# A change to a kernel

A Trainium2 kernel in raw Bass. Each change is traced through the code before it is run; then its result is given, and at the end why.

## The inputs

The reference program's inputs, by name, type and shape:

~~~text
x: float32 [3125, 128]
src: int32 [103125]
dst: int32 [103125]
edge_type_200: int32 [103125]
edge_weight: float32 [103125]
L0_gnn_W_self: float32 [128, 128]
L0_gnn_b_self: float32 [128]
L0_gnn_W_nb: float32 [128, 128]
L0_gnn_b_nb: float32 [128]
L0_gnn_gamma: float32 [128]
L0_gnn_beta: float32 [128]
L1_gnn_mlp_w1: float32 [256, 64]
L1_gnn_mlp_b1: float32 [64]
L1_gnn_mlp_w2: float32 [64, 1]
L1_gnn_mlp_b2: float32 [1]
L1_gnn_conv_w: float32 [128, 128]
L1_gnn_conv_b: float32 [128]
L2_gnn_rel_emb: float32 [200, 128]
L2_gnn_W_lin: float32 [128, 128]
L2_gnn_W_attn: float32 [1, 128]
~~~

## The kernel

This version passes the check below. Parts that the changes do not touch are left out, as marked.

~~~python
from contextlib import ExitStack
import concourse.bass as bass
from concourse import mybir
F32 = mybir.dt.float32
BF16 = mybir.dt.bfloat16
I32 = mybir.dt.int32
ALU = mybir.AluOpType
ACT = mybir.ActivationFunctionType
AX = mybir.AxisListType
P = 128
N = 3125
F = 128
# ... lines 13 to 15 left out
B = (N + P - 1) // P
SLOT = 64
NG = -(-B // 4)
PB = (B + 1) // 2
BE = 2 * PB
CW = 16
CPB = P // CW
NCH = PB * CPB
# ... lines 24 to 33 left out
EPS = 1e-9
BIG = 1e30
def build(nc, x, src, dst, etype, eweight, w_self, b_self, w_nb, b_nb, gamma, beta,
          w1, b1, w2, b2, conv_w, conv_b, rel, w_lin_t, w_attn, out):
    ctx = ExitStack()
    with ctx:
        def sb(name, shape, dt=F32):
            return ctx.enter_context(nc.sbuf_tensor(name, shape, dt))
        def sem(name):
            return ctx.enter_context(nc.semaphore(name))
        X = sb("X", [P, B, F])
        Hn = sb("Hn", [P, B, F])
        TB = sb("TB", [P, B, F])
        AGG = sb("AGG", [P, BE, F])
        STR = sb("STR", [P, 2, 2, B, P])
        stream = STR[:].rearrange("p a q h d -> p (a q h d)")
        T1 = stream[:, 0:B * F].rearrange("p (b f) -> p b f", f=F)
        T2 = stream[:, B * F:2 * B * F].rearrange("p (b f) -> p b f", f=F)
        STC = stream[:, 0:B2 * P].bitcast(BF16).rearrange("p (a x d) -> p a x d", a=2, x=B2)
        TB3 = stream[:, B2 * P:B2 * P + 3 * B * F // 2].bitcast(BF16).rearrange("p (b w f) -> p b w f", w=3, f=F)
        inT = stream[:, 2 * B * F:2 * B * F + 4 * 4 * P].rearrange("p (a n) -> p a n", a=4)
        GB = [stream[:, i * SLOT * HID:(i + 1) * SLOT * HID] for i in range(2)]
        SB = [t.bitcast(BF16).rearrange("p (x d) -> p x d", d=P) for t in
              (stream[:, 2 * SLOT * HID:2 * SLOT * HID + B2 * P // 2], TB[:].rearrange("p b f -> p (b f)"))]
        aggf = AGG[:].rearrange("p b f -> p (b f)")
        QB = aggf[:, 0:B * HID].rearrange("p (b f) -> p b f", f=HID)
        BC = [stream[:, i * 1024:(i + 1) * 1024].bitcast(BF16) for i in range(4)]
        srcE = sb("srcE", [P, BE, SLOT], I32)
        typE = sb("typE", [P, BE, SLOT], I32)
        ewE = sb("ewE", [P, BE, SLOT])
        maskE = sb("maskE", [P, BE, SLOT])
        wE = srcE[:].bitcast(F32)
        RV = ewE[:].rearrange("p b s -> p (b s)")
        loT = sb("loT", [P, PB * P], BF16)
        hiT = sb("hiT", [P, PB * P], BF16)
        thT = sb("thT", [P, PB * P], BF16)
        W3 = sb("W3", [P, 3, PB * P], BF16)
        wT = [W3[:, i, :] for i in range(3)]
        mT = sb("mT", [P, PB * P], BF16)
        rT = sb("rT", [P, PB * P])
        LO = [sb(f"LO{i}", [P, P, CW], BF16) for i in range(4)]
        HM = [sb(f"HM{i}", [P, B2, CW], BF16) for i in range(2)]
        HW = [sb(f"HW{i}", [P, 3, B2, CW], BF16) for i in range(2)]
        HH = [HW[i // 2][:, i % 2, 0:B, :] for i in range(4)]
# ... lines 78 to 83 stand in the diff
              (LO[2][:].rearrange("p a b -> p (a b)").bitcast(F32), LO[3][:].rearrange("p a b -> p (a b)").bitcast(F32),
               stream[:, free:free + GT * HID], aggf[:, B * HID:B * HID + GT * HID])]
        LS = [LO[i][:].rearrange("p a b -> p (a b)") for i in range(4)]
        iotaLo = sb("iotaLo", [P, P, CW], BF16)
        iotaHi = sb("iotaHi", [P, B, CW], BF16)
        iotaP = sb("iotaP", [P, 1])
        halfB = sb("halfB", [P, 1])
        slotI = sb("slotI", [P, SLOT])
        ident = sb("ident", [P, P])
        upper = sb("upper", [P, P])
        ones = sb("ones", [P, P])
        wself_s = sb("wself_s", [F, F])
        wnb_s = sb("wnb_s", [F, F])
        w1_s = sb("w1_s", [F, 2 * HID])
        conv_s = sb("conv_s", [F, F])
        wlin_s = sb("wlin_s", [F, F])
        bias0 = sb("bias0", [P, 2, F])
        bias1 = sb("bias1", [P, 2 * HID])
# ... lines 102 to 108 left out
        dstS = T2[:, 0:7, :].rearrange("p b f -> p (b f)")[:, 0:HTP].bitcast(I32)
        dnext = AGG[:, 0:7, :].rearrange("p b f -> p (b f)")[:, 0:HT].bitcast(I32)
        ddiff = AGG[:, 7:14, :].rearrange("p b f -> p (b f)")[:, 0:HT]
        dloI = T2[:, 7:14, :].rearrange("p b f -> p (b f)")[:, 0:HTP].bitcast(I32)
        dlo = T1[:, 0:4, :].rearrange("p b f -> p (b f)").bitcast(BF16)[:, 0:HTP]
        dhi = T1[:, 4:8, :].rearrange("p b f -> p (b f)").bitcast(BF16)[:, 0:HTP]
        tmpE = T1[:, 0:13, :].rearrange("p b f -> p (b f)").rearrange("p (b s) -> p b s", s=SLOT)
        tmpI = T2[:, 0:13, :].rearrange("p b f -> p (b f)").bitcast(I32).rearrange("p (b s) -> p b s", s=SLOT)
        bfE = T1[:, 13:20, :].rearrange("p b f -> p (b f)").bitcast(BF16)[:, 0:BE * SLOT].rearrange(
            "p (b s) -> p b s", s=SLOT)
        bfT = T2[:, 13:20, :].rearrange("p b f -> p (b f)").bitcast(BF16)[:, 0:BE * SLOT].rearrange(
            "p (b s) -> p b s", s=SLOT)
        deg = sb("deg", [P, BE])
        tot = sb("tot", [P, B])
        scn = sb("scn", [P, B])
        rowf = sb("rowf", [P, B])
        rowI = sb("rowI", [P, B], I32)
        c1 = sb("c1", [P, BE])
        c2 = sb("c2", [P, BE])
        c3 = sb("c3", [P, BE])
        c4 = sb("c4", [P, BE])
        flagI = sb("flagI", [1, 1], I32)
# ... lines 131 to 136 stand in the diff
        idxA = sb("idxA", [P, GC, GT], I32)
        idxS = [sb(f"idxS{i}", [P, GT], I32) for i in range(4)]
        idxB = [sb(f"idxB{i}", [P, 1], I32) for i in range(2)]
        ZW = EP * HID // P // GT
        zrow = stream[:, 2 * B * F:2 * B * F + ZW]
        zero_l = sb("zero_l", [1, P], BF16)[:]
        zero_r = sb("zero_r", [1, B], BF16)[:]
        bank = [ctx.enter_context(nc.psum_tensor(f"bank{i}", [P, 512], F32)) for i in range(8)]
        gsrc, gdst, gtyp = (t[:].bitcast(I32)[:, 0:ST] for t in (loT, hiT, thT))
        gdstF, gwF, gew = (t.bitcast(F32)[:, 0:ST] for t in (wT[0], wT[2], mT[:]))
        gadj = wT[1].bitcast(I32)[:, 0:ST]
        LOf = [LO[i][:].rearrange("p a b -> p (a b)").bitcast(F32) for i in range(4)]
        gA, gB, gM, gMx = (LOf[0][:, i * P:(i + 1) * P] for i in range(4))
        gG, gO = LOf[1][:, 0:AW], LOf[1][:, AW:2 * AW]
        gPQ = LOf[1][:, 2 * AW:2 * AW + 2 * HID]
        gLow = LOf[2][:, 0:P]
        gc = LOf[2][:, P:P + 16]
        gi = LOf[2][:, P + 16:P + 20].bitcast(I32)
        zeros = stream[:, 0:AR * AW // P]
# ... lines 156 to 171 left out
        dve_step = sem("dve_step")
# ... lines 173 to 182 left out
        typ_rows = sem("typ_rows")
# ... lines 184 to 186 left out
        lo_ready = sem("lo_ready")
        lo_stored = sem("lo_stored")
# ... lines 189 to 218 left out
        bc_got = [sem(f"bc_got{i}") for i in range(4)]
        bc_hot = sem("bc_hot")
        look_done = sem("look_done")
        look_used = sem("look_used")
# ... lines 223 to 234 left out
        names = ["first"] + [f"wt{i}" for i in range(3)] + [f"pass{i}" for i in range(6)]
# ... lines 236 to 242 left out
        CHUNKS_BEFORE = [0, 2 * NCH, 3 * NCH, None, None]
# ... lines 244 to 251 left out
        def _(sp):
            sp.dma_start(dstS[0:HP, 0:HT], dst[0:E, :].rearrange("(p t) o -> p (t o)", p=HP)).then_inc(dst_loaded, 16)
            sp.dma_start(dnext[0:HP, :], dst[1:E + 1, :].rearrange("(p t) o -> p (t o)", p=HP)).then_inc(dst_loaded, 16)
            sp.dma_start(X[:], x_v).then_inc(x_loaded, 16)
            for t, a in ((wself_s[:], w_self), (wnb_s[:], w_nb), (w1_s[:, 0:HID], w1[0:F, :]),
                         (w1_s[:, HID:2 * HID], w1[F:2 * F, :]), (conv_s[:], conv_w), (wlin_s[:], w_lin_t),
                         (bias0[:, 0, :], b_self.broadcast_to([P, F])), (bias0[:, 1, :], b_nb.broadcast_to([P, F])),
                         (bias1[:, HID:2 * HID], b1.broadcast_to([P, HID])), (biasc[:], conv_b.broadcast_to([P, F])),
                         (gam_s[:], gamma.broadcast_to([P, F])), (bet_s[:], beta.broadcast_to([P, F])),
                         (wat_s[:], w_attn.broadcast_to([P, F])), (w2_s[:], w2.broadcast_to([P, HID])),
                         (b2_s[:], b2.broadcast_to([P, 1])), (rel_s[:, 0, :], rel[0:P, :]),
# ... lines 263 to 265 left out
            sp.dma_start(p_flat.rearrange("(p k n) f -> p k (n f)", p=P, k=GT),
                         zrow[:, None, :].broadcast_to([P, GT, ZW])).then_inc(flat_zeroed, 16)
            sp.dma_start(idxA[:], src[0:EP, 0:1].rearrange("(c p t) o -> p c (t o)", p=P, t=GT)).then_inc(idx_loaded, 16)
            def rows():
                sp.wait_ge(lo_ready, 1)
                sp.dma_start(lo_dram.rearrange("k d e -> d k e"), bfE.rearrange("p (k q) s -> p k (q s)", q=2)).then_inc(lo_stored, 16)
                sp.wait_ge(lo_ready, 2)
                sp.dma_start(tl_dram.rearrange("k d e -> d k e"), bfT.rearrange("p (k q) s -> p k (q s)", q=2)).then_inc(lo_stored, 16)
                sp.wait_ge(p_ready, 1)
                sp.dma_start(p_tab.rearrange("(b p) f -> p b f", p=P), T1[:, :, 0:HID]).then_inc(p_stored, 16)
                flat = p_flat.rearrange("(c p t) f -> c p (t f)", p=P, t=GT)
                def put(c, u, k):
                    sp.wait_ge(p_got[u], k)
                    sp.dma_start(flat[bass.ds(c, 1), :, :].rearrange("c p f -> p (c f)"),
# ... lines 280 to 287 left out
                lod = lo_dram.rearrange("k (c d) e -> (k c) (d e)", d=CW)
                def broadcast(c, u):
                    sp.dma_start(BC[u], lod[bass.ds(c, 1), :].broadcast_to([P, CW * P])).then_inc(bc_got[u], 16)
                for u in range(4):
                    broadcast(u, u)
                with sp.Fori(1, NCH // 4) as i:
# ... lines 294 to 296 left out
                def fetch(g, k, par, first):
                    if not first:
                        sp.wait_ge(spmm_done, k + (g * PB - 1))
                    sp.dma_start(STC[:, par].rearrange("p x d -> p (x d)"),
                                 strips[bass.ds(k, 1)].rearrange("k p n -> p (k n)")).then_inc(strip_got[par], 16)
# ... lines 302 to 314 left out
            def general():
# ... lines 316 to 319 left out
                def sums(g):
# ... lines 321 to 325 left out
                    with nc.allow_non_contiguous_dma(reason="a column of sums"):
                        sp.dma_start(c1[:, 0:B], acc[0:B * P, F:F + 1].rearrange("(b p) f -> p (b f)", p=P)).then_inc(g_sums, 16)
                sums(0)
                sp.wait_ge(p_ready, 1)
                sp.dma_start(p_tab.rearrange("(b p) f -> p b f", p=P), T1[:, :, 0:HID]).then_inc(p_stored, 16)
                sp.dma_start(q_tab.rearrange("(b p) f -> p b f", p=P), T1[:, :, HID:2 * HID]).then_inc(p_stored, 16)
# ... lines 332 to 334 left out
                with nc.allow_non_contiguous_dma(reason="columns of the look-ups"):
                    sp.dma_start(s_tab.rearrange("(b p) o -> p (b o)", p=P), c3[:, 0:B]).then_inc(g_col_set, 16)
# ... lines 337 to 342 left out
            sp.dma_start(out_v, T1).then_inc(out_stored, 16)
            sp.wait_ge(out_stored, 16)
        @block.gpsimd
        def _(pool):
# ... lines 347 to 350 left out
            made_one(pool.iota(T1[:, 8:24, :].rearrange("p b f -> p (b f)").bitcast(I32), [[1, P], [0, CW]], base=0, channel_multiplier=0))
# ... lines 352 to 359 left out
            def rows():
                pool.wait_ge(row_ready, 1)
                for arr, dstt, s in ((src, srcE, src_rows), (eweight, ewE, ew_rows), (etype, typE, typ_rows)):
                    for b in range(B):
                        pool.indirect_dma_start(out=dstt[:, b, :], out_offset=None, in_=arr,
                                                in_offset=bass.IndirectOffsetOnAxis(ap=rowI[:, b:b + 1], axis=0)).then_inc(s, 16)
                pool.wait_ge(idx_loaded, 16)
                pool.wait_ge(p_stored, 16)
                def gather(c, u, k, put):
                    if put is not None:
                        pool.wait_ge(p_put[u], put)
                    pool.tensor_copy(idxS[u][:], idxA[:, bass.ds(c, 1), :].rearrange("p c t -> p (c t)")).then_inc(idx_set, 1)
                    pool.wait_ge(idx_set, k)
                    pool.nop(nofuse=True)
                    for t in range(GT):
                        pool.indirect_dma_start(out=PG[u][:, t, :], out_offset=None, in_=p_tab,
                                                in_offset=bass.IndirectOffsetOnAxis(ap=idxS[u][:, t:t + 1], axis=0)).then_inc(p_got[u], 16)
                def slots(b, par, k, used, puts):
                    if used is not None:
                        pool.wait_ge(blk_used, used)
                    pool.tensor_copy(idxB[par][:], rowI[:, bass.ds(b, 1)]).then_inc(idx_set, 1)
# ... lines 381 to 383 left out
                    pool.nop(nofuse=True)
                    pool.indirect_dma_start(out=GB[par], out_offset=None, in_=p_flat,
                                            in_offset=bass.IndirectOffsetOnAxis(ap=idxB[par][:], axis=0)).then_inc(blk_got[par], 16)
                def four(m, first, last=False):
# ... lines 388 to 390 left out
                    slots(m * 2, 0, k + 3, None if first else m * 2 - 1,
# ... lines 392 to 395 left out
                    slots(m * 2 + 1, 1, k + (5 if last else 6), None if first else m * 2,
# ... lines 397 to 406 left out
            def general():
                def gate():
                    pool.nop(nofuse=True)
                def gather(o, t, i, s):
                    pool.indirect_dma_start(out=o, out_offset=None, in_=t,
                                            in_offset=bass.IndirectOffsetOnAxis(ap=gi[:, i:i + 1], axis=0)).then_inc(s, 16)
                pool.affine_select(out=gLow, in_=ones[:], compare_op=ALU.is_gt, fill=0.0,
                                   base=0, pattern=[[-1, P]], channel_multiplier=1).then_inc(g_low, 1)
                s = tile_sems["first"]
                pool.wait_ge(g_seg_set, 16)
                with pool.Fori(0, ST) as t:
# ... lines 418 to 422 left out
                    pool.indirect_dma_start(out=seg, out_offset=bass.IndirectOffsetOnAxis(ap=gi[:, 1:2], axis=0),
# ... lines 424 to 433 left out
                def add_rows(g):
                    s = tile_sems[f"pass{g}"]
                    pool.wait_ge(g_tab_set, 32 * (g + 1))
                    with pool.Fori(0, ST) as t:
# ... lines 438 to 442 left out
                        pool.indirect_dma_start(out=acc, out_offset=bass.IndirectOffsetOnAxis(ap=gi[:, 1:2], axis=0),
# ... lines 444 to 459 left out
        def _(act):
# ... lines 461 to 466 left out
            def transposed(n):
                for j in range(NG * n):
                    k, w = turned[0], min(4, B - 4 * (j // n)) * P
                    act.wait_ge(tp_ready, k + 1)
                    act.copy(inT[:, k % 4, 0:w], bank[k % 2][:, 0:w]).then_inc(inT_ready, 1)
                    turned[0] += 1
            def save_chunk(k, c, to, c0):
                act.wait_ge(chunk_built, k * CPB + (c0 + c + 1))
                for j in range(2):
                    m = act.copy(to[:, :, c * CW + j * 8:c * CW + j * 8 + 8],
                                 bank[2 * (c % 2) + j][:, 0:8 * B2].rearrange("p (d x) -> p x d", x=B2))
                m.then_inc(chunk_saved, 1)
            def mlp_and_strips():
                tld = tl_dram.rearrange("k (c d) e -> (k c) (d e)", d=CW)
                def broadcast(c, u):
                    act.dma_start(BR[u], tld[bass.ds(c, 1), :].broadcast_to([P, CW * P])).then_inc(br_got[u], 16)
                act.wait_ge(lo_stored, 32)
                for u in range(2):
                    broadcast(u, u)
                def half(k, par, q, stored, gelu=True):
                    if q == 0 and stored is not None:
                        act.wait_ge(strip_put[par], stored)
                    for c in range(4 * q, 4 * q + 4):
                        save_chunk(k, c, SB[par], NCH)
# ... lines 491 to 496 left out
                    if q == 1:
                        act.wait_ge(chunk_saved, k * CPB + (NCH + CPB))
                        act.dma_start(strips[bass.ds(k, 1)].rearrange("k p n -> p (k n)"),
# ... lines 500 to 509 left out
            def one_pass(g):
                c0, k0 = CHUNKS_BEFORE[g], g * PB
                def chunks(k, par, first):
                    for c in range(CPB):
                        if c == 0 and not first:
                            act.wait_ge(spmm_done, k + (k0 - 1))
                        save_chunk(k, c, STR[:, par].rearrange("p q h d -> p (q h) d"), c0)
                def agg(k, par):
                    act.wait_ge(spmm_done, k + (k0 + 1))
                    act.copy(AGG[:, bass.ds(k * 2, 2), :], bank[4 + par][:, 0:2 * F].rearrange("p (q f) -> p q f", q=2)).then_inc(agg_saved, 1)
# ... lines 520 to 536 left out
            column(c2[:, 0:B], c1[:, 0:B], ACT.Sqrt)
            def rows():
                column(wE, wE, ACT.Exp)
                one_pass(0)
                column(c2[:, 0:B], c1[:, 0:B], ACT.Sqrt)
                transposed(2)
                column(c2[:, 0:B], c1[:, 0:B], ACT.Sqrt)
                column(c2[:, 0:B], c1[:, 0:B], ACT.Sqrt)
                column(c2[:, 0:B], c1[:, 0:B], ACT.Sqrt)
# ... lines 546 to 548 left out
                column(c2[:, 0:B], c1[:, 0:B], ACT.Sqrt)
                one_pass(1)
                transposed(1)
                column(c2[:, 0:B], c1[:, 0:B], ACT.Sqrt)
                column(rT[:], rT[:], ACT.Sigmoid)
                one_pass(2)
                transposed(1)
                column(c2[:, 0:B], c1[:, 0:B], ACT.Sqrt)
                column(c2[:, 0:B], c1[:, 0:B], ACT.Sqrt)
                one_pass(3)
                one_pass(4)
            def general():
                root = (c2[:, 0:B], c1[:, 0:B], ACT.Sqrt)
# ... lines 562 to 586 left out
        def _(pe):
            pe.wait_ge(const_made, 6)
            pe.wait_ge(zeros_made, 2)
            pe.matmul(bank[0][:, 0:B], zero_l, zero_r, start=True, stop=False, skip_group_check=True)
            with pe.Fori(0, HTP // CW // 4) as i:
                for u in range(4):
                    pe.wait_ge(hist_full, i * 4 + (u + 1))
                    for t in range(CW):
                        m = pe.matmul(bank[0][:, 0:B], LO[u][0:HP, :, t], HH[u][0:HP, :, t],
                                      start=False, stop=False, skip_group_check=True)
                    m.then_inc(hist_used, 1)
            pe.matmul(bank[0][:, 0:B], zero_l, zero_r, start=False, stop=True, skip_group_check=True).then_inc(hist_done, 1)
            pe.wait_ge(deg_ready, 1)
            pe.matmul(bank[1][:, 0:B], upper[:], deg[:, 0:B], start=True, stop=True)
            pe.matmul(bank[1][:, 32:32 + B], ones[:], deg[:, 0:B], start=True, stop=True).then_inc(prefix_done, 1)
            pe.wait_ge(bad_ready, 1)
            pe.matmul(bank[2][:, 0:1], ones[:], bad[:, 0:1], start=True, stop=True).then_inc(bad_summed, 1)
            turns = [0]
            def turn(t):
# ... lines 606 to 608 left out
                for k in range(PB):
                    m = pe.transpose(bank[k // 4][:, (k % 4) * P:(k % 4 + 1) * P],
# ... lines 611 to 614 left out
            def linear(pairs):
# ... lines 616 to 618 left out
                for j in range(NG * n + 1):
                    if j < NG * n:
# ... lines 621 to 623 left out
                        for i, b in enumerate(range(4 * (j // n), min(4 * (j // n) + 4, B))):
                            m = pe.transpose(bank[k % 2][:, i * P:(i + 1) * P], pairs[j % n][0][:, b, :], ident[:])
                        m.then_inc(tp_ready, 1)
                    if j >= 1:
# ... lines 628 to 634 left out
                        for c in range(min(4, B - 4 * g)):
                            for i in range(n):
                                m = pe.matmul(bank[2 + o % 2][:, c * P:(c + 1) * P],
# ... lines 638 to 642 left out
            def build_chunk(k, c, c0, parts, first):
                pe.wait_ge(hot_full, k * CPB + (c0 + c + 1))
                if not first:
                    pe.wait_ge(chunk_saved, k * CPB + (c0 + c - 1))
                for i in range(CW):
                    for w in range(parts):
                        m = pe.matmul(bank[2 * (c % 2) + i // 8][:, (i % 8) * B2:(i % 8 + 1) * B2],
# ... lines 650 to 652 left out
            def one_pass(g):
                c0, k0, parts = CHUNKS_BEFORE[g], g * PB, 3
                pe.wait_ge(pass_in, g + 1)
                def step(par, q, h):
                    o = bank[4 + par][:, q * F:(q + 1) * F]
# ... lines 658 to 663 left out
                def product(k, par, first, some=range(B2)):
                    if some[0] == 0:
                        pe.wait_ge(chunk_saved, k * CPB + (c0 + CPB))
                        if not first:
# ... lines 668 to 672 left out
                def pair(k, par, first, before, first_sums):
                    for c in range(CPB):
                        build_chunk(k, c, c0, parts, first and c < 2)
                        if before:
                            product(k - 1, 1 - par, first_sums, range(B2 * c // CPB, B2 * (c + 1) // CPB))
                if g >= 3:
                    def hop(k, par, got, first):
                        pe.wait_ge(strip_got[par], got)
                        if not first:
# ... lines 682 to 700 left out
            def rows():
# ... lines 702 to 709 left out
                def strips_and_types(k, first):
                    for c in range(CPB):
                        build_chunk(k, c, NCH, 1, False)
                        pe.wait_ge(br_hot, k * CPB + (c + 1))
                        if c % 4 == 0 and not first:
                            pe.wait_ge(br_taken, k * 2 + (c // 4 - 1))
                        for i in range(CW):
                            o = 2 * (c % 4 * CW + i)
                            for w in range(3):
                                m = pe.matmul(bank[4 + c // 4][:, o:o + 2], BR[c % 2][:, i * P:(i + 1) * P], rtab[:, w, :],
# ... lines 720 to 728 left out
                def look_up(c, u, first):
                    pe.wait_ge(bc_hot, c + 1)
                    if not first:
                        pe.wait_ge(look_used, c - 1)
                    for i in range(CW):
                        for w in range(3):
                            m = pe.matmul(bank[u][:, i * B:(i + 1) * B], LS[u][:, i * P:(i + 1) * P], stab[:, w, :],
                                          start=(w == 0), stop=(w == 2))
                    m.then_inc(look_done, 1)
                for u in range(2):
                    look_up(u, u, True)
                with pe.Fori(1, NCH // 2) as i:
# ... lines 741 to 746 left out
            def general():
                s = tile_sems["first"]
                with pe.Fori(0, ST) as t:
                    pe.wait_ge(s["staged"], t + 1)
                    pe.matmul(bank[0][:, 0:P], gA, ident[:], start=True, stop=True)
                    pe.matmul(bank[1][:, 0:P], gB, ident[:], start=True, stop=True).then_inc(s["row"], 1)
                def add_rows(g):
                    s = tile_sems[f"pass{g}"]
                    with pe.Fori(0, ST) as t:
                        pe.wait_ge(s["staged"], t + 1)
                        pe.matmul(bank[0][:, 0:P], gA, ident[:], start=True, stop=True).then_inc(s["row"], 1)
                        pe.wait_ge(s["scaled"], t + 1)
                        pe.matmul(bank[1][:, 0:AW], gM, gG, start=True, stop=True).then_inc(s["summed"], 1)
# ... lines 760 to 774 left out
        def _(v):
            n = [0, 0]
            def link(ins):
                n[0] += 1
                ins.then_inc(dve_step, 1)
                v.wait_ge(dve_step, n[1] + n[0])
            def tt(o, a, b, op):
                link(v.tensor_tensor(o, a, b, op))
            def ts(o, a, s1, s2, op0, op1=ALU.bypass):
                link(v.tensor_scalar(o, a, s1, s2, op0, op1) if s2 is not None else v.tensor_scalar(o, a, s1, None, op0))
            def red(o, a, op):
                link(v.tensor_reduce(o, a, AX.X, op))
            def bcb(c):
                return c[:, :, None].broadcast_to([P, B, F])
            def row(r):
                return r[:, None, :].broadcast_to([P, B, F])
# ... lines 791 to 794 left out
            def rstd(scale, add):
                n[0] += 1
                v.tensor_scalar(c1[:, 0:B], c1[:, 0:B], scale, add, ALU.mult, ALU.add).then_inc(dve_step, 1)
                v.wait_ge(dve_step, n[1] + n[0])
                v.nop().then_inc(col_ready, 1)
                ask_column()
                link(v.reciprocal(c2[:, 0:B], c2[:, 0:B]))
            def ask(ins):
                link(ins)
                v.nop().then_inc(col_ready, 1)
                ask_column()
            def centred(o, i):
                red(c3[:, 0:B], i, ALU.add)
                ts(c3[:, 0:B], c3[:, 0:B], 1.0 / F, None, ALU.mult)
                tt(o, i, bcb(c3[:, 0:B]), ALU.subtract)
                tt(T2, o, o, ALU.mult)
                red(c1[:, 0:B], T2, ALU.add)
            def norm_in():
                centred(Hn[:], X[:])
                rstd(1.0 / F, LN_EPS)
                link(v.scalar_tensor_tensor(out=Hn[:], in0=Hn[:], scalar=0.0, in1=bcb(c2[:, 0:B]),
# ... lines 816 to 822 left out
            link(v.tensor_copy(iotaLo[:].rearrange("p a b -> p (a b)"), T1[:, 8:24, :].rearrange("p b f -> p (b f)").bitcast(I32)))
            link(v.tensor_copy(slotI[:], slotI[:].bitcast(I32)))
            link(v.tensor_copy(iotaP[:], iotaP[:].bitcast(I32)))
            ts(halfB[:], iotaP[:], float(SLOT), float(B), ALU.is_ge, ALU.mult)
            ts(iotaHi[:], iotaLo[:, 0:B, :], halfB[:, 0:1], None, ALU.add)
# ... lines 828 to 830 left out
            red(bad[0:HP, 1:2], ddiff[0:HP, :], ALU.min)
            ts(bad[0:HP, 0:1], bad[0:HP, 1:2], 0.0, None, ALU.is_lt)
            ts(dloI[0:HP, 0:HT], dstS[0:HP, 0:HT], P - 1, None, ALU.bitwise_and)
            ts(dstS[0:HP, 0:HT], dstS[0:HP, 0:HT], 7, None, ALU.logical_shift_right)
            link(v.tensor_copy(dlo[0:HP, 0:HT], dloI[0:HP, 0:HT]))
            link(v.tensor_copy(dhi[0:HP, 0:HT], dstS[0:HP, 0:HT]))
            def hist(c, u, wait):
                if wait is not None:
                    v.wait_ge(hist_used, wait)
                v.tensor_tensor(LO[u][0:HP], dlo[0:HP, None, bass.ds(c * CW, CW)].broadcast_to([HP, P, CW]),
                                iotaLo[0:HP], ALU.is_equal)
                v.tensor_tensor(HH[u][0:HP], dhi[0:HP, None, bass.ds(c * CW, CW)].broadcast_to([HP, B, CW]),
# ... lines 843 to 845 left out
            with v.Fori(1, HTP // CW // 4) as i:
# ... lines 847 to 850 left out
            v.tensor_copy(deg[:, 0:B], bank[0][:, 0:B]).then_inc(deg_ready, 1)
            v.wait_ge(deg_ready, 1)
            v.wait_ge(prefix_done, 1)
            link(v.tensor_copy(tot[:], bank[1][:, 32:32 + B]))
            link(v.tensor_tensor_scan(scn[:], tot[:], tot[:], 0.0, ALU.add, ALU.bypass))
            tt(scn[:], scn[:], tot[:], ALU.subtract)
            tt(rowf[:], scn[:], bank[1][:, 0:B], ALU.add)
            v.tensor_copy(rowI[:], rowf[:]).then_inc(row_ready, 1)
            red(bad[:, 2:3], deg[:, 0:B], ALU.max)
            ts(bad[:, 2:3], bad[:, 2:3], float(SLOT), None, ALU.is_gt)
            ts(c3[:, 0:B], slotI[:, 0:B], 2.0 * P * GT, float(2 * P * GT - SLOT), ALU.mult, ALU.add)
            tt(c3[:, 0:B], scn[:], c3[:, 0:B], ALU.is_gt)
            red(bad[:, 3:4], c3[:, 0:B], ALU.max)
            tt(bad[:, 2:3], bad[:, 2:3], bad[:, 3:4], ALU.add)
            n[0] += 1
            v.tensor_tensor(bad[:, 0:1], bad[:, 0:1], bad[:, 2:3], ALU.add).then_inc(dve_step, 1)
            v.wait_ge(dve_step, n[0])
            v.nop().then_inc(bad_ready, 1)
            v.wait_ge(bad_summed, 1)
            v.tensor_scalar(flagI[0:1, 0:1], bank[2][0:1, 0:1], 0.0, None, ALU.is_equal).then_inc(flag_ready, 1)
            tt(maskE[:], slotI[:, None, :].broadcast_to([P, BE, SLOT]), deg[:, :, None].broadcast_to([P, BE, SLOT]), ALU.is_lt)
# ... lines 872 to 875 left out
            def turned(fn):
                turns[0] += 1
                v.wait_ge(tout_ready, turns[0])
                for b4 in range(4):
                    w = min(512, PB * P - b4 * 512)
                    fn(slice(b4 * 512, b4 * 512 + w), bank[b4][:, 0:w])
                v.nop().then_inc(tout_used, 1)
            def turn_in():
                v.nop().then_inc(tin_ready, 1)
            def split3(cols, a):
                link(v.tensor_copy(wT[0][:, cols], a))
                tt(rT[:, cols], a, wT[0][:, cols], ALU.subtract)
                link(v.tensor_copy(wT[1][:, cols], rT[:, cols]))
                tt(rT[:, cols], rT[:, cols], wT[1][:, cols], ALU.subtract)
                link(v.tensor_copy(wT[2][:, cols], rT[:, cols]))
            def chunk(k, c, c0, first, weights, parts):
                at = bass.ds(k * P + c * CW, CW)
                u = c % 2
                if not first:
                    v.wait_ge(chunk_built, k * CPB + (c0 + c - 1))
                v.tensor_tensor(HM[u][:], hiT[:, None, at].broadcast_to([P, B2, CW]),
                                iotaLo[:, 0:B2, :], ALU.is_equal).then_inc(dve_step, 1)
                n[0] += 1
                v.tensor_tensor(LO[u][:], loT[:, None, at].broadcast_to([P, P, CW]), iotaLo[:], ALU.is_equal)
                v.wait_ge(dve_step, n[1] + n[0])
                v.tensor_tensor(HW[u][:, 0:parts], HM[u][:, None, :, :].broadcast_to([P, parts, B2, CW]),
                                weights[:, :, None, at].broadcast_to([P, parts, B2, CW]), ALU.mult).then_inc(hot_full, 1)
            def one_pass(g):
                v.nop().then_inc(pass_in, 1)
                if g < 3:
# ... lines 906 to 911 left out
                            chunk(k, c, c0, False, W3[:], 3)
                    n[1] = 0
                    n[0] += NCH - 2 * CPB
                v.wait_ge(agg_saved, (g + 1) * PB)
            outs = [0]
            def linear(o, bias):
                v.nop().then_inc(lin_in, 1)
                for g in range(NG):
                    k, m = outs[0], min(4, B - 4 * g)
                    v.wait_ge(lin_ready, k + 1)
                    got = bank[2 + k % 2][:, 0:m * P].rearrange("p (b f) -> p b f", f=F)
                    if bias is None:
                        i = v.tensor_copy(o[:, 4 * g:4 * g + m, :], got)
                    else:
                        i = v.tensor_tensor(o[:, 4 * g:4 * g + m, :], got, bias[:, None, :].broadcast_to([P, m, F]), ALU.add)
                    i.then_inc(lin_taken, 1)
                    outs[0] += 1
# ... lines 929 to 955 stand in the diff
                tt(X[:], X[:], T1, ALU.add)
            def l1_project():
                norm_in()
                link(v.memset(bias1[:, 0:HID], 0.0))
                linear(T1, bias1[:])
                v.nop().then_inc(p_ready, 1)
            def l1_output():
                tt(A, A, TB[:], ALU.add)
                tt(A, A, bcb(dinv[:]), ALU.mult)
                linear(T1, biasc[:])
                tt(X[:], X[:], T1, ALU.add)
            def l2_columns():
                norm_in()
                tt(T1, Hn[:], row(wat_s[:]), ALU.mult)
                red(c3[:, 0:B], T1, ALU.add)
            def l2_types():
                v.wait_ge(w_loaded, 16 * 17)
                tt(T2[:, 0, :], rel_s[:, 0, :], wat_s[:], ALU.mult)
                red(rcol[:, 0:1], T2[:, 0, :], ALU.add)
                link(v.memset(rcol[:, 1:2], 0.0))
                tt(T2[0:NREL - P, 1, :], rel_s[0:NREL - P, 1, :], wat_s[0:NREL - P, :], ALU.mult)
                red(rcol[0:NREL - P, 1:2], T2[0:NREL - P, 1, :], ALU.add)
# ... lines 978 to 982 left out
            def l2_output():
                linear(T1, None)
                link(v.scalar_tensor_tensor(out=X[:], in0=T1, scalar=0.0, in1=X[:], op0=ALU.max, op1=ALU.add))
            def l3_input():
                norm_in()
                ts(c1[:, 0:B], deg[:, 0:B], 1.0, None, ALU.max)
                v.nop().then_inc(col_ready, 1)
                ask_column()
                link(v.reciprocal(c2[:, 0:B], c2[:, 0:B]))
                ts(c3[:, 0:B], deg[:, 0:B], 1.0, None, ALU.min)
                tt(dis[:], c2[:, 0:B], c3[:, 0:B], ALU.mult)
                tt(TB[:], Hn[:], bcb(dis[:]), ALU.mult)
# ... lines 995 to 999 left out
            def l3_middle():
                tt(A, A, bcb(dis[:]), ALU.mult)
                tt(Hn[:], Hn[:], A, ALU.add)
                tt(TB[:], A, bcb(dis[:]), ALU.mult)
            def l3_output():
                tt(A, A, bcb(dis[:]), ALU.mult)
                tt(Hn[:], Hn[:], A, ALU.add)
                link(v.scalar_tensor_tensor(out=T1, in0=Hn[:], scalar=1.0 / 3.0, in1=X[:], op0=ALU.mult, op1=ALU.add))
                v.nop().then_inc(final_ready, 1)
            def rows():
                v.wait_ge(src_rows, 16 * B)
                link(v.memset(srcE[:, B:BE, :], 0))
                ts(tmpI, srcE[:], P - 1, None, ALU.bitwise_and)
                link(v.tensor_copy(tmpE, tmpI))
                turn_in()
                link(v.tensor_copy(bfE, tmpI))
                v.nop().then_inc(lo_ready, 1)
                turned(lambda c, a: link(v.tensor_copy(loT[:, c], a)))
                ts(tmpI, srcE[:], 7, None, ALU.logical_shift_right)
                link(v.tensor_copy(tmpE, tmpI))
                turn_in()
# ... lines 1021 to 1032 stand in the diff
                tt(wE, ewE[:], maskE[:], ALU.mult)
                tt(wE, wE, tmpE, ALU.add)
                red(c1[:], wE, ALU.max)
                ask(v.tensor_tensor(wE, wE, c1[:, :, None].broadcast_to([P, BE, SLOT]), ALU.subtract))
# ... lines 1037 to 1051 stand in the diff
                link(v.tensor_copy(QB, T1[:, :, HID:2 * HID]))
                v.nop().then_inc(q_saved, 1)
                v.wait_ge(p_stored, 16)
                link(v.memset(wE, 0.0))
                def slots(par):
                    return GB[par].rearrange("p (s f) -> p s f", f=HID)
                def half(k, q, got, first):
                    for c in range(4 * q, 4 * q + 4):
                        chunk(k, c, NCH, False, mT[:, None, :], 1)
                        types(k, c)
                    if got is not None:
                        v.wait_ge(blk_got[q], got)
                        v.tensor_tensor(slots(q), slots(q), QB[:, bass.ds(k * 2 + q, 1), :].broadcast_to([P, SLOT, HID]),
                                        ALU.add).then_inc(blk_added, 1)
                    take(k, q)
                    if not first:
                        logits(k * 2 + (q - 1), 1 - q)
                def types(k, c):
                    v.wait_ge(br_got[c % 2], k * (16 * CPB // 2) + 16 * (c // 2 + 1))
                    v.tensor_scalar(BR[c % 2], BR[c % 2], iotaP[:, 0:1], None, ALU.is_equal).then_inc(br_hot, 1)
                def take(k, q):
                    at = bass.ds(k * P + q * (4 * CW), 4 * CW)
                    tt(HR[:], thT[:, None, at].broadcast_to([P, 2, 4 * CW]),
                       iotaLo[:, 0:2, 0:1].broadcast_to([P, 2, 4 * CW]), ALU.is_equal)
                    v.wait_ge(br_looked, k * CPB + (4 * q + 4))
                    tt(VR[:], bank[4 + q][:, 0:8 * CW].rearrange("p (i h) -> p h i", h=2), HR[:], ALU.mult)
                    v.nop().then_inc(br_taken, 1)
                    tt(RV[:, at], VR[:, 0, :], VR[:, 1, :], ALU.add)
                def logits(b, par):
                    v.wait_ge(blk_gelu, b + 1)
                    link(v.tensor_tensor(slots(par), slots(par), w2_s[:, None, :].broadcast_to([P, SLOT, HID]), ALU.mult))
                    link(v.tensor_reduce(wE[:, bass.ds(b, 1), :].rearrange("p b s -> p (b s)"), slots(par), AX.X, ALU.add))
                    v.nop().then_inc(blk_used, 1)
# ... lines 1085 to 1087 left out
                n0 = n[0]
                with v.Fori(1, PB - 1) as k:
# ... lines 1090 to 1092 left out
                    assert n[0] - n0 == STEPS
                n[1] = 0
                n[0] = n0 + (PB - 2) * STEPS
                half(PB - 1, 0, 16 * PB, False)
                for c in range(4, CPB):
                    chunk(PB - 1, c, NCH, False, mT[:, None, :], 1)
                    types(PB - 1, c)
                take(PB - 1, 1)
                logits(B - 1, 0)
                v.nop().then_inc(col_ready, 1)
                ask_column()
                tt(wE, wE, maskE[:], ALU.mult)
                turn_in()
                red(c1[:], wE, ALU.add)
                rstd(1.0, 1.0)
                link(v.tensor_copy(dinv[:], c2[:, 0:B]))
                v.wait_ge(strip_put[0], 16 * (PB - PB // 2))
                v.wait_ge(strip_put[1], 16 * (PB // 2))
                tt(TB[:], Hn[:], bcb(dinv[:]), ALU.mult)
                turned(split3)
                one_pass(1)
                l1_output()
# ... lines 1115 to 1148 stand in the diff
                tt(rT[:], rT[:], mT[:], ALU.mult)
                link(v.tensor_copy(wT[0][:], rT[:]))
                tt(rT[:], rT[:], wT[0][:], ALU.subtract)
                link(v.tensor_copy(wT[1][:], rT[:]))
                tt(rT[:], rT[:], wT[1][:], ALU.subtract)
                link(v.tensor_copy(wT[2][:], rT[:]))
                link(v.tensor_copy(TB[:], Hn[:]))
                one_pass(2)
                l2_output()
                l3_input()
                split_table()
                one_pass(3)
                l3_middle()
                split_table()
                one_pass(4)
                l3_output()
            def general():
                def tile_loop(steps, body):
                    n0 = n[0]
                    with v.Fori(0, ST) as t:
                        n[1] = t * steps
                        body(t)
                        assert n[0] - n0 == steps, n[0] - n0
                    n[1] = 0
                    n[0] = n0 + steps * ST
                def at(a, t):
                    return a[:, bass.ds(t, 1)]
# ... lines 1176 to 1178 left out
                v.nop().then_inc(g_seg_in, 1)
                v.wait_ge(g_low, 1)
                ts(gc[:, 5:6], iotaP[:], float(B * P), None, ALU.add)
                def first(t):
                    s = tile_sems["first"]
# ... lines 1184 to 1186 left out
                    link(v.tensor_copy(gA, gc[:, 2:3].broadcast_to([P, P])))
                    v.tensor_copy(gB, gc[:, 3:4].broadcast_to([P, P])).then_inc(s["staged"], 1)
                    v.wait_ge(s["row"], t + 1)
                    ts(gM, bank[0][:, 0:P], gc[:, 2:3], None, ALU.is_equal)
                    tt(gMx, gM, gLow, ALU.mult)
                    red(gc[:, 4:5], gMx, ALU.add)
                    ts(gc[:, 4:5], gc[:, 4:5], 0.0, None, ALU.is_equal)
# ... lines 1194 to 1198 left out
                    tt(gMx, bank[1][:, 0:P], gM, ALU.mult)
                    ts(gM, gM, 1.0, BIG, ALU.subtract, ALU.mult)
                    tt(gMx, gMx, gM, ALU.add)
                    red(gc[:, 7:8], gMx, ALU.max)
# ... lines 1203 to 1205 left out
                tile_loop(17, first)
# ... lines 1207 to 1212 left out
                v.nop().then_inc(col_ready, 1)
                ask_column()
                def add_rows(g):
                    s = tile_sems[f"pass{g}"]
                    link(v.memset(zeros, 0.0))
                    link(v.memset(gG, 0.0))
                    v.nop().then_inc(g_pass_in, 1)
                    def tile(t):
                        link(v.tensor_copy(gc[:, 2:3], at(gdstF, t)))
                        link(v.tensor_copy(gc[:, 3:4], at(gwF, t)))
                        link(v.tensor_copy(gi[:, 0:1], at(gsrc, t)))
                        link(v.tensor_copy(gi[:, 1:2], at(gadj, t)))
                        v.tensor_copy(gA, gc[:, 2:3].broadcast_to([P, P])).then_inc(s["staged"], 1)
                        v.wait_ge(s["row"], t + 1)
                        ts(gM, bank[0][:, 0:P], gc[:, 2:3], None, ALU.is_equal)
                        v.wait_ge(s["got"], t * 16 + 16)
                        link(v.tensor_scalar(gG[:, 0:F], gG[:, 0:F], gc[:, 3:4], None, ALU.mult))
                        v.tensor_copy(gG[:, F:F + 1], gc[:, 3:4]).then_inc(s["scaled"], 1)
                        v.wait_ge(s["summed"], t + 1)
                        v.tensor_copy(gO, bank[1][:, 0:AW]).then_inc(s["ready"], 1)
                        v.wait_ge(s["added"], t * 16 + 16)
# ... lines 1234 to 1240 stand in the diff
                v.wait_ge(p_stored, 32)
                def wt1(t):
                    s = tile_sems["wt1"]
                    link(v.tensor_copy(gi[:, 0:1], at(gsrc, t)))
                    v.tensor_copy(gi[:, 1:2], at(gdst, t)).then_inc(s["staged"], 1)
                    v.wait_ge(s["got"], t * 32 + 32)
                    v.tensor_tensor(gPQ[:, 0:HID], gPQ[:, 0:HID], gPQ[:, HID:2 * HID], ALU.add).then_inc(s["row"], 1)
                    v.wait_ge(s["scaled"], t + 1)
                    tt(gG[:, 0:HID], gG[:, 0:HID], w2_s[:], ALU.mult)
                    red(at(gwF, t), gG[:, 0:HID], ALU.add)
                tile_loop(3, wt1)
                v.nop().then_inc(col_ready, 1)
                ask_column()
                add_rows(1)
                rstd(1.0, 1.0)
                link(v.tensor_copy(dinv[:], c2[:, 0:B]))
                tt(TB[:], Hn[:], bcb(dinv[:]), ALU.mult)
# ... lines 1258 to 1261 left out
                v.nop().then_inc(g_col, 1)
# ... lines 1263 to 1269 left out
                v.nop().then_inc(col_ready, 1)
# ... lines 1271 to 1308 left out
~~~

## The check

Each version is built for the chip and then run in the instruction-level simulator with its race detector on. The run must end, and the outputs must be finite and agree with the reference within bounds. A version can fail by a data race, a semaphore race, a deadlock, NaN or inf, wrong values, a read of memory that it has not written, or a refusal by the build. The simulator fills memory that was never written with NaN and refuses most reads of bytes that still belong to an earlier tile.

## Change 1, to the kernel above

~~~diff
--- before.py
+++ after.py
@@ -78,6 +78,7 @@
         VP = sb("VP", [P, B, CW])
         HR = sb("HR", [P, 2, 4 * CW], BF16)
         VR = sb("VR", [P, 2, 4 * CW])
+        VPS = [VP[:], stream[:, 4096:4096 + B * CW].rearrange("p (h i) -> p h i", i=CW)]
         BR = [W3[:].rearrange("p w c -> p (w c)")[:, i * CW * P:(i + 1) * CW * P] for i in range(2)]
         free = 2 * SLOT * HID + B2 * P // 2
         PG = [t.rearrange("p (t f) -> p t f", f=HID) for t in
@@ -131,6 +132,7 @@
         bad = sb("bad", [P, 4])
         dinv = sb("dinv", [P, B])
         dis = sb("dis", [P, B])
+        dev, fac = dinv, dis
         stab = sb("stab", [P, 3, B], BF16)
         rtab = sb("rtab", [P, 3, 2], BF16)
         rcol = sb("rcol", [P, 2])
@@ -929,27 +931,32 @@
                 v.wait_ge(lin_taken, outs[0])
             A = AGG[:, 0:B, :]
             def l0_output():
-                tt(A, A, bcb(c4[:, 0:B]), ALU.mult)
                 tt(T2, A, A, ALU.mult)
                 red(c1[:, 0:B], T2, ALU.add)
                 v.nop().then_inc(col_ready, 1)
                 ask_column()
+                tt(c2[:, 0:B], c2[:, 0:B], c4[:, 0:B], ALU.mult)
                 ts(c2[:, 0:B], c2[:, 0:B], EPS, None, ALU.add)
                 link(v.reciprocal(c2[:, 0:B], c2[:, 0:B]))
+                tt(c2[:, 0:B], c2[:, 0:B], c4[:, 0:B], ALU.mult)
                 tt(A, A, bcb(c2[:, 0:B]), ALU.mult)
                 v.wait_ge(w_loaded, 16 * 17)
                 tt(bias0[:, 0, :], bias0[:, 0, :], bias0[:, 1, :], ALU.add)
                 linear(T1, bias0[:, 0, :])
-                ts(T1, T1, 0.5, None, ALU.mult)
-                tt(T2, T1, T1, ALU.mult)
-                red(c1[:, 0:B], T2, ALU.add)
+                centred(T1, T1)
+                link(v.tensor_copy(dev[:], c1[:, 0:B]))
+                tt(c3[:, 0:B], c3[:, 0:B], c3[:, 0:B], ALU.mult)
+                link(v.scalar_tensor_tensor(out=c1[:, 0:B], in0=c3[:, 0:B], scalar=float(F), in1=dev[:],
+                                            op0=ALU.mult, op1=ALU.add))
                 v.nop().then_inc(col_ready, 1)
                 ask_column()
-                ts(c2[:, 0:B], c2[:, 0:B], EPS, None, ALU.add)
+                ts(c2[:, 0:B], c2[:, 0:B], 0.5, EPS, ALU.mult, ALU.add)
                 link(v.reciprocal(c2[:, 0:B], c2[:, 0:B]))
-                tt(T1, T1, bcb(c2[:, 0:B]), ALU.mult)
-                centred(T1, T1)
+                ts(fac[:], c2[:, 0:B], 0.5, None, ALU.mult)
+                tt(dev[:], dev[:], fac[:], ALU.mult)
+                tt(c1[:, 0:B], dev[:], fac[:], ALU.mult)
                 rstd(1.0 / F, LN_EPS)
+                tt(c2[:, 0:B], c2[:, 0:B], fac[:], ALU.mult)
                 tt(T1, T1, bcb(c2[:, 0:B]), ALU.mult)
                 tt(T1, T1, row(gam_s[:]), ALU.mult)
                 tt(T1, T1, row(bet_s[:]), ALU.add)
@@ -1021,12 +1028,6 @@
                 turned(lambda c, a: link(v.tensor_scalar(hiT[:, c], a, halfB[:, 0:1], None, ALU.add)))
                 turn_in()
                 turned(lambda c, a: link(v.tensor_copy(mT[:, c], a)))
-                v.wait_ge(typ_rows, 16 * B)
-                link(v.memset(typE[:, B:BE, :], 0))
-                ts(tmpI, typE[:], P - 1, None, ALU.bitwise_and)
-                link(v.tensor_copy(bfT, tmpI))
-                v.nop().then_inc(lo_ready, 1)
-                v.wait_ge(lo_stored, 32)
                 v.wait_ge(ew_rows, 16 * B)
                 link(v.memset(ewE[:, B:BE, :], 0.0))
                 ts(tmpE, maskE[:], 1.0, BIG, ALU.subtract, ALU.mult)
@@ -1037,15 +1038,22 @@
                 tt(wE, wE, maskE[:], ALU.mult)
                 turn_in()
                 red(c4[:], wE, ALU.add)
-                ts(c4[:], c4[:], 1e-30, None, ALU.max)
+                ts(c4[:], c4[:], 0.5, None, ALU.max)
                 link(v.reciprocal(c4[:], c4[:]))
                 turned(split3)
+                v.wait_ge(lo_stored, 16)
                 one_pass(0)
                 l0_output()
+                v.wait_ge(typ_rows, 16 * B)
+                link(v.memset(typE[:, B:BE, :], 0))
+                ts(tmpI, typE[:], P - 1, None, ALU.bitwise_and)
+                link(v.tensor_copy(bfT, tmpI))
+                v.nop().then_inc(lo_ready, 1)
                 ts(tmpI, typE[:], 7, None, ALU.logical_shift_right)
                 link(v.tensor_copy(tmpE, tmpI))
                 turn_in()
                 turned(lambda c, a: link(v.tensor_copy(thT[:, c], a)))
+                v.wait_ge(lo_stored, 32)
                 l2_types()
                 parts3(rtab, rcol[:])
                 l1_project()
@@ -1115,34 +1123,51 @@
                 l2_columns()
                 parts3(stab, c3[:, 0:B])
                 v.nop().then_inc(s_ready, 1)
-                def hot(c, u, k, first):
-                    v.wait_ge(bc_got[u], k * 16)
+                def low(j, u, k, first):
+                    v.wait_ge(bc_got[u], k)
                     if not first:
-                        v.wait_ge(look_done, c - 1)
+                        v.wait_ge(look_done, j - 1)
                     v.tensor_scalar(LS[u % 2], BC[u], iotaP[:, 0:1], None, ALU.is_equal).then_inc(bc_hot, 1)
-                    v.tensor_tensor(HM[u % 2][:, 0:B, :], hiT[:, None, bass.ds(c * CW, CW)].broadcast_to([P, B, CW]),
+                def high(j, u):
+                    n[0] += 1
+                    v.tensor_tensor(HM[u % 2][:, 0:B, :], hiT[:, None, bass.ds(j * CW, CW)].broadcast_to([P, B, CW]),
                                     iotaHi[:], ALU.is_equal).then_inc(dve_step, 1)
-                    n[0] += 1
                 def pick(c, u):
                     v.wait_ge(look_done, c + 1)
+                    v.tensor_tensor(VPS[u % 2], bank[u % 2][:, 0:CW * B].rearrange("p (i h) -> p h i", h=B),
+                                    HM[u % 2][:, 0:B, :], ALU.mult).then_inc(look_used, 1)
+                def sum_up(c, u):
+                    v.wait_ge(look_used, c + 1)
                     v.wait_ge(dve_step, n[1] + n[0])
-                    tt(VP[:], bank[u][:, 0:CW * B].rearrange("p (i h) -> p h i", h=B), HM[u][:, 0:B, :], ALU.mult)
-                    v.nop().then_inc(look_used, 1)
-                    link(v.tensor_reduce(rT[:, bass.ds(c * CW, CW)], VP[:].rearrange("p h i -> p i h"), AX.X, ALU.add))
-                hot(0, 0, 1, True)
-                for u in range(1, 4):
-                    hot(u, u, 1, u < 2)
-                    pick(u - 1, (u - 1) % 2)
+                    n[0] += 1
+                    v.tensor_reduce(rT[:, bass.ds(c * CW, CW)], VPS[u % 2].rearrange("p h i -> p i h"),
+                                    AX.X, ALU.add).then_inc(dve_step, 1)
+                low(0, 0, 16, True)
+                high(0, 0)
+                low(1, 1, 16, True)
+                high(1, 1)
+                v.wait_ge(dve_step, n[0])
+                pick(0, 0)
+                for j in (2, 3):
+                    low(j, j, 16, False)
+                    sum_up(j - 2, j)
+                    high(j, j)
+                    pick(j - 1, j - 1)
                 n0 = n[0]
                 with v.Fori(1, NCH // 4) as i:
-                    n[1] = (i - 1) * 12
+                    n[1] = (i - 1) * 8
                     for u in range(4):
-                        hot(i * 4 + u, u, i + 1, False)
-                        pick(i * 4 + (u - 1), (u - 1) % 2)
-                    assert n[0] - n0 == 12
+                        low(i * 4 + u, u, i * 16 + 16, False)
+                        sum_up(i * 4 + (u - 2), u)
+                        high(i * 4 + u, u)
+                        pick(i * 4 + (u - 1), u + 3)
+                    assert n[0] - n0 == 8
                 n[1] = 0
-                n[0] = n0 + 12 * (NCH // 4 - 1)
+                n[0] = n0 + 8 * (NCH // 4 - 1)
+                sum_up(NCH - 2, 0)
                 pick(NCH - 1, 1)
+                sum_up(NCH - 1, 1)
+                v.wait_ge(dve_step, n[0])
                 tt(rT[:], rT[:], RV, ALU.add)
                 v.nop().then_inc(col_ready, 1)
                 ask_column()
@@ -1234,7 +1259,7 @@
                     tile_loop(6, tile)
                     v.wait_ge(g_sums, 32 * (g + 1))
                 add_rows(0)
-                ts(c4[:, 0:B], c1[:, 0:B], 1e-30, None, ALU.max)
+                ts(c4[:, 0:B], c1[:, 0:B], 0.5, None, ALU.max)
                 link(v.reciprocal(c4[:, 0:B], c4[:, 0:B]))
                 l0_output()
                 l1_project()
~~~

### Trace

1. The diff in order, without judgement.
   - `VPS`: a second product buffer, `stream[:, 4096:4096 + B * CW]`, which is 400 fp32 columns since B = 25 and CW = 16.
   - `dev, fac = dinv, dis`: two [P, B] columns get second names.
   - `l0_output`: the scaling by `c4` is moved onto columns. The second normalisation and the centring are merged. It touches c1, c2, c3, c4, dinv, dis, T1, T2 and A.
   - `rows`: the `typE` low-bit block moves from before pass 0 to after `l0_output`. `lo_stored` is now waited at 16 before the pass and at 32 later. The floor for `c4` becomes 0.5.
   - Look-up: `hot`/`pick` become `low`/`high`/`pick`/`sum_up`. It touches LS, HM, VPS, rT, banks 0 and 1, `bc_got`, `bc_hot`, `look_done`, `look_used` and `dve_step`, with 8 counts per trip instead of 12.
   - `general`: the same 0.5 floor.

2. Does `VPS[1]` overlap anything live? `BC[0..3]` cover stream 0..4096, so 4096..4496 begins just after them. T2 covers 3200..6400, so the new buffer lies in T2. T2's last writer before the look-up is `centred` inside `norm_in`, called by `l2_columns`, and each operation there goes through `link`, which waits. `tt(T1, Hn[:], ...)` writes 0..3200 only. inT starts at 6400. The later overwriters include pass 2's STR saves and the `STC` fetches. Pass 2 follows `v.wait_ge(dve_step, n[0])` after the last `sum_up`. The gate of the first STC fetch is left out. The printed `l2_output` and `l3_input` still use T1 and T2 before pass 3, so stream is live on DVE well past the look-up. Both VPS entries are fp32 [P, 25, 16], matching the bank view and HM.

3. Are `dev` and `fac` free during `l0_output`? In `rows`, `dinv` is first written for its own use by `tensor_copy(dinv[:], c2[:, 0:B])` after the logits, and `dis` in `l3_input`. In `general`, `dinv` is set after `add_rows(1)`. All of these come after `l0_output`, so no live value is lost. `dev` is written by a copy of c1 before its first read, and `fac` by `ts(fac[:], ...)` before its first read.

4. First normalisation. Before: A·c4 divided by (‖A·c4‖ + EPS). Now c2 = ‖A‖·c4 + EPS, then reciprocal, then times c4, then times A. These agree for positive c4. Does a node without edges break it? There, wE times the mask sums to 0, so c4 = 1/0.5 = 2. A is 0, c2 = 0·2 + 1e-9, the reciprocal is 1e9, times 2 is 2e9, and times 0 is 0. With the old floor, c4 = 1e30 would have given 1e39, an infinity, times 0; the 0.5 floor is what prevents that.

5. Does 0.5 alter a node that has edges? In `rows`, c1 holds the row maximum, which is subtracted before `Exp`. The largest unmasked term is therefore about 1 and the sum is at least about 1, so the floor does not act. In `general`, `red(gc[:, 7:8], gMx, ALU.max)` computes a segment maximum, but the lines that subtract it are left out; nothing printed contradicts the same bound.

6. Second normalisation. `centred(T1, T1)` leaves c3 = mean, T1 = t − mean and c1 = Σ(t − mean)². `dev` copies c1, c3 is squared, and c1 = 128·mean² + dev = Σt². The column root gives ‖t‖, and 0.5‖t‖ + EPS equals the old denominator. fac = 0.5 / denominator, so the old normalised vector is t·fac. Its centred square sum is dev·fac², built in two `tt` lines. `rstd` then gives the reciprocal deviation, times fac, times T1. The algebra matches. An all-zero row gives fac = 5e8, dev 0 and c2 about 1.6e11 for an LN_EPS near 1e-5, times 0: finite.

7. Do the ScalarE requests still match? Old `l0_output` asked for three columns: before the linear, after it, and in `rstd`. The new one asks at the same three places. ACT's order of root, `transposed(2)`, root, root is kept. c4 is not touched by `column(c2, c1)`. Each request follows a linked instruction, so the trailing `nop` is not the completion signal itself. That matters because the Trainium skill's PSUM page warns that a nop can increment while engine work is in flight.

8. The moved type block. Before pass 0 DVE now waits `lo_stored` 16. SP's second store waits `lo_ready` 2, which DVE raises only after `l0_output`, so only the first store can supply that 16. The full 16 means all of bfE has left T1 columns 13..20 before `pass_in` lets STR be overwritten. Between the bfE copy and that wait, only tmpE (T1 0..13) and tmpI (T2 0..13) are written.

9. Does SP stall something pass 0 needs? Its next entries in `rows` are the second store, `p_ready` and the p_tab store; none feeds pass 0. ACT waits `lo_stored` 32 in `mlp_and_strips`, after pass 0 and the layer-0 columns. No cycle arises. ACT's BR loads overwrite W3, whose last readers are pass 0's `HW` products, finished before `lo_ready` 2.

10. Is bfT safe while its store runs? It lies in T2 13..20. The following `ts(tmpI, typE[:], 7, ...)` writes T2 0..13 and tmpE is T1 0..13. The wait for 32 comes before `l2_types` and before `norm_in` rewrites all of T2. T1 and T2 are dead after `tt(X[:], X[:], T1, ALU.add)`. typE waits for `typ_rows` before it is read. No turn was moved, so the `tin_ready` order stays.

11. Look-up start. low/high 0 and 1 fill LS[0], LS[1], HM[0], HM[1]; `dve_step` is waited in full, and n[1] is 0 after pass 1. pick(0) waits `look_done` 1 and writes VP. At j = 2, low waits `look_done` 1, so chunk 0's matmuls have finished with LS[0]. sum_up(0) waits `look_used` 1, then reduces VP; high(2) rewrites HM[0], whose reader pick(0) is covered by that same wait. pick(1) uses HM[1] and VPS[1], both ready.

12. j = 3: sum_up(1) waits `look_used` 2 and all of `dve_step`, covering sum_up(0) and high(2). pick(2) may then overwrite VP and read HM[0]. So from j = 3 on, each pick's producer and its buffer's old reader are closed by `v.wait_ge(dve_step, n[1] + n[0])` in the preceding `sum_up`. The DVE pipeline drain is not relied on, which is right, since the Trainium skill's VectorE page says it does not make a same-engine read safe.

13. Middle trip i = 2: n[1] = 8, j = 8..11. u = 0: sum_up(6, 0), high(8), pick(7, 3) with parity 1. u = 1: sum_up(7, 1), high(9), pick(8, 4) with parity 0. Parities match the chunk and the bank. Two counts per u give 8, as asserted. `bc_got` is waited at i·16 + 16 = 48, the third load of that buffer.

14. Last trip i = 25 (NCH = 104): low(103) waits `look_done` 102 and pick(102) is issued. Then sum_up(102, 0) waits for everything, including high(103) and sum_up(101). pick(103, 1) and sum_up(103, 1) follow, then a full wait before `tt(rT[:], rT[:], RV, ALU.add)`. n0 + 8·25 is the right total.

15. Banks and deadlock. PE's look_up(c) waits `look_used` c − 1, so pick(c − 2) has finished reading bank c % 2; the increment now sits on the multiply itself. pick(j − 1) needs chunk j − 1, which needs low(j − 1) and pick(j − 3), both issued earlier on DVE. No wait points forward. The SP reload gate is left out; the `bc_hot` counts it could use are unchanged.

16. Weighing. No fault was found. The riskiest new access is a pick's overwrite of a VPS buffer, closed by the full `dve_step` wait in the preceding `sum_up`. Residual doubt lies in the omitted general-path weights and the first STC fetch gate. The forecast is that the version passes.

Verdict before the run: it passes the check (chance of passing: 90 in 100).

### Result

The version passed the check.

## Why change 1 passed

A near version produced NaN or inf:

~~~text
NonfiniteError: c2 has 9600 nonfinite elements, 2.34375%
~~~

From that version to this one:

~~~diff
--- before.py
+++ after.py
@@ -1039,5 +1039,5 @@
                 turn_in()
                 red(c4[:], wE, ALU.add)
-                ts(c4[:], c4[:], 1e-30, None, ALU.max)
+                ts(c4[:], c4[:], 0.5, None, ALU.max)
                 link(v.reciprocal(c4[:], c4[:]))
                 turned(split3)
@@ -1260,5 +1260,5 @@
                     v.wait_ge(g_sums, 32 * (g + 1))
                 add_rows(0)
-                ts(c4[:, 0:B], c1[:, 0:B], 1e-30, None, ALU.max)
+                ts(c4[:, 0:B], c1[:, 0:B], 0.5, None, ALU.max)
                 link(v.reciprocal(c4[:, 0:B], c4[:, 0:B]))
                 l0_output()
~~~

`l0_output` no longer scales `A` by `c4` at full size; it folds `c4` into a column: `tt(c2[:, 0:B], c2[:, 0:B], c4[:, 0:B], ALU.mult)` after the reciprocal. That product is where it could most easily have broken.

For a row without edges the masked sum is 0. With the near version's floor of 1e-30, `c4` is 1e30. `A` is 0, so `c2` is EPS = 1e-9, its reciprocal is 1e9, and the product is 1e39, beyond the fp32 maximum of about 3.4e38. The floor of 0.5 makes `c4` 2 and the product 2e9, which is finite. This rule is arithmetic on the code.

The message says `c2` has 9600 nonfinite elements, 2.34375%, so 409600 in all. That is P·B·F = 128·25·128, the size of the broadcast read in `tt(A, A, bcb(c2[:, 0:B]), ALU.mult)`, the likely instruction. 9600/128 is 75 rows, which matches the 3200 − 3125 padding rows.

The old kernel had the 1e-30 floor too, but it multiplied `A`, which is 0, by 1e30 first and never multiplied the 1e9 by `c4`. For rows with edges in `rows()`, the subtracted maximum makes the sum about 1 or more, so 0.5 does not act.

On a chip. No chip run of this version is shown, and a pass in the simulator leaves that open.

The trace in hindsight. The forecast was right. Step 4 decided it: it worked out the 1e39 overflow and named the 0.5 floor as what prevents it, and the near run confirms that. Step 16 ranked the `VPS` overwrite as the riskiest access instead, though its ordering in steps 11 to 14 holds on recount.

Step 8 is false as worded: "only tmpE (T1 0..13) and tmpI (T2 0..13) are written". `loT`, `hiT`, `mT`, `ewE`, `wE`, `c1`, `c4`, `rT` and `wT` are written there too; the claim holds only within `stream`.

The STC gate, the SP reload gate and the general path's weights rested on left-out lines. The pass shows no fault from them on the path that ran; whether the check also ran the other path is not shown. LN_EPS near 1e-5 in step 6 was a guess.

To carry over. When a scale is moved from a zero tensor onto a reciprocal column, multiply the extremes for an empty row, padding rows included, and check that the floor keeps the product of the two reciprocals inside fp32.
